# A change to a kernel

A Trainium2 kernel in Tile for eight cores. Each change is traced through the code before it is run; then its result is given, and at the end why.

## The inputs

From the reference program:

~~~python
kernel_name = 'mk_xattn_seq_d2_seqx_r4_8c29da'
~~~

The reference program's inputs, by name, type and shape, before any split over the cores:

~~~text
x: bfloat16 [2, 512, 320]
ctx_768: bfloat16 [2, 1024, 192]
L0_xattn_w_q: bfloat16 [320, 320]
L0_xattn_w_k: bfloat16 [192, 320]
L0_xattn_w_v: bfloat16 [192, 320]
L0_xattn_w_k_dis: bfloat16 [192, 320]
L0_xattn_w_v_dis: bfloat16 [192, 320]
L0_xattn_w_out: bfloat16 [320, 320]
L0_xattn_b_out: bfloat16 [320]
L1_xattn_Wq: bfloat16 [320, 320]
L1_xattn_Wk: bfloat16 [192, 320]
L1_xattn_Wv: bfloat16 [192, 320]
L1_xattn_Wo: bfloat16 [320, 320]
L1_xattn_bo: bfloat16 [320]
~~~

## The kernel

This version passes the check below.

~~~python
import concourse.bass as bass
from concourse import mybir
from concourse.kernels.custom_comms.operand import get_peer_info
from concourse.libnrt import PhysicalAddress, logical_to_physical_core_id
BF = mybir.dt.bfloat16
F32 = mybir.dt.float32
ALU = mybir.AluOpType
ACT = mybir.ActivationFunctionType
ET = mybir.EngineType
PS = bass.MemoryType.PSUM
EC = [(0, 112), (112, 112), (224, 96)]
N_KB = 8
SHIFT = 32.0
def input_shard_spec():
    return {
        "x": ("core_a", ("core_b", "hbm"), None),
        "ctx_768": ("core_a", None, None),
    }
def kernel(tc, ins, outs):
    nc = tc.nc
    out = outs[0]
    x, ctx = ins["x"], ins["ctx_768"]
    ctx0 = ctx[0, :, :]
    with (
        tc.tile_pool(name="const", bufs=1) as cp,
        tc.tile_pool(name="work", bufs=1) as wp,
        tc.tile_pool(name="pt", bufs=14) as ptp,
        tc.manual_schedule(),
    ):
        x_sb = cp.tile([128, 320], BF, name="x_sb")
        tok = cp.tile([128, 192], BF, name="tok")
        wq0 = cp.tile([112, 3, 320], BF, name="wq0")
        wkd = cp.tile([96, 2, 320], BF, name="wkd")
        wk0 = cp.tile([96, 2, 320], BF, name="wk0")
        wvd = cp.tile([96, 2, 320], BF, name="wvd")
        wv0 = cp.tile([96, 2, 320], BF, name="wv0")
        wout = cp.tile([80, 4, 320], BF, name="wout")
        ctx_sb = cp.tile([128, N_KB, 192], BF, name="ctx_sb")
        wk1 = cp.tile([96, 2, 384], BF, name="wk1")
        wq1 = cp.tile([112, 3, 384], BF, name="wq1")
        wv1 = cp.tile([96, 2, 320], BF, name="wv1")
        wo = cp.tile([128, 3, 320], BF, name="wo")
        b0 = cp.tile([128, 320], BF, name="b0")
        sel0 = cp.tile([128, 128], BF, name="sel0")
        v_sb = cp.tile([128, N_KB, 20, 17], BF, name="v_sb")
        kbd = cp.tile([80, 4, 2, 48], BF, name="kbd")
        vbd = cp.tile([80, 4, 2, 48], BF, name="vbd")
        def rows(eng, t, w):
            eng.dma_start(out=t[:, 0:2, 0:320], in_=w[0:224, :].rearrange("(c p) e -> p c e", p=112))
            eng.dma_start(out=t[0:96, 2, 0:320], in_=w[224:320, :])
        def dcs(eng, t, w):
            eng.dma_start(out=t[:, :, 0:320], in_=w[:, :].rearrange("(c p) e -> p c e", p=96))
        zero = cp.tile([128, 512], BF, name="zero")
        ones = cp.tile([128, 128], BF, name="ones")
        ident = cp.tile([128, 128], BF, name="ident")
        nc.vector.memset(zero[:], 0.0)
        nc.vector.memset(tok[64:128, :], 0.0)
        nc.vector.memset(tok[32:64, :], 0.0)
        nc.vector.memset(b0[:], 0.0)
        nc.sync.dma_start(out=x_sb[:], in_=x[0, :, :])
        nc.gpsimd.memset(ident[:], 1.0)
        nc.gpsimd.affine_select(out=ident[:], in_=ident[:], compare_op=ALU.is_equal, fill=0.0, base=0,
                                pattern=[[-1, 128]], channel_multiplier=1)
        nc.scalar.dma_start(out=tok[0:32, :], in_=ctx0[0:32, :])
        nc.scalar.dma_start(out=tok[32:48, :], in_=ctx0[1008:1024, :])
        rows(nc.sync, wq0, ins["L0_xattn_w_q"])
        dcs(nc.scalar, wkd, ins["L0_xattn_w_k_dis"])
        nc.scalar.preload_act_table_set("natural_log_exp_and_others")
        dcs(nc.sync, wk0, ins["L0_xattn_w_k"])
        dcs(nc.sync, wvd, ins["L0_xattn_w_v_dis"])
        dcs(nc.sync, wv0, ins["L0_xattn_w_v"])
        nc.sync.dma_start(out=wout[:], in_=ins["L0_xattn_w_out"][:, :].rearrange("(c p) e -> p c e", p=80))
        nc.sync.dma_start(out=ctx_sb[:], in_=ctx0.rearrange("(p b) c -> p b c", b=N_KB))
        dcs(nc.sync, wk1, ins["L1_xattn_Wk"])
        rows(nc.sync, wq1, ins["L1_xattn_Wq"])
        dcs(nc.sync, wv1, ins["L1_xattn_Wv"])
        mpar = cp.tile([80, 2], F32, name="mpar")
        nc.gpsimd.memset(mpar[:], 1.0)
        nc.gpsimd.affine_select(out=mpar[:, 1:2], in_=mpar[:, 1:2], compare_op=ALU.is_ge, fill=0.0, base=-40,
                                pattern=[[0, 1]], channel_multiplier=1)
        nc.gpsimd.affine_select(out=mpar[:, 0:1], in_=mpar[:, 0:1], compare_op=ALU.is_ge, fill=0.0, base=39,
                                pattern=[[0, 1]], channel_multiplier=-1)
        b16 = cp.tile([96, 6], BF, name="b16")
        nc.gpsimd.memset(b16[:], 2.0)
        nc.gpsimd.memset(b16[:, 2:3], 1.0)
        nc.gpsimd.memset(b16[:, 5:6], 1.0)
        nc.gpsimd.affine_select(out=b16[:], in_=b16[:], compare_op=ALU.is_ge, fill=0.0, base=0,
                                pattern=[[-16, 6]], channel_multiplier=1)
        nc.gpsimd.affine_select(out=b16[:], in_=b16[:], compare_op=ALU.is_ge, fill=0.0, base=15,
                                pattern=[[16, 6]], channel_multiplier=-1)
        mq = cp.tile([128, 8], F32, name="mq")
        nc.gpsimd.memset(mq[:], 1.0)
        nc.gpsimd.affine_select(out=mq[:], in_=mq[:], compare_op=ALU.is_ge, fill=0.0, base=0,
                                pattern=[[-16, 8]], channel_multiplier=1)
        nc.gpsimd.affine_select(out=mq[:], in_=mq[:], compare_op=ALU.is_ge, fill=0.0, base=15,
                                pattern=[[16, 8]], channel_multiplier=-1)
        nc.gpsimd.dma_start(out=b0[0:1, :], in_=ins["L0_xattn_b_out"][:].unsqueeze(0))
        nc.gpsimd.dma_start(out=b0[1:2, :], in_=ins["L1_xattn_bo"][:].unsqueeze(0))
        w1o = ins["L1_xattn_Wo"]
        nc.gpsimd.dma_start(out=wo[0:64, 0, :], in_=w1o[0:64, :])
        nc.gpsimd.dma_start(out=wo[:, 1:3, :], in_=w1o[64:320, :].rearrange("(c p) e -> p c e", p=128))
        nc.vector.memset(kbd[:], 0.0)
        nc.vector.memset(ones[:], 1.0)
        nc.vector.memset(sel0[:], 0.0)
        nc.vector.memset(sel0[0:1, :], 1.0)
        nc.vector.memset(wk1[:, :, 320:384], 0.0)
        nc.vector.memset(wq1[:, :, 320:384], 0.0)
        nc.vector.memset(v_sb[:, :, :, 16:17], 1.0)
        xt = wp.tile([112, 3, 128], BF, name="xt")
        tokT = wp.tile([96, 2, 3, 16], BF, name="tokT")
        qt = wp.tile([80, 4, 128], BF, name="qt")
        e0t = wp.tile([96, 4, 128], BF, name="e0t")
        r0 = wp.tile([128, 4, 6], BF, name="r0")
        r16 = wp.tile([128, 4, 6, 16], BF, name="r16")
        p0 = wp.tile([96, 4, 128], BF, name="p0")
        vw = wp.tile([96, 4, 320], BF, name="vw")
        ctxT = wp.tile([96, 2, 1024], BF, name="ctxT")
        kt = wp.tile([128, 3, 1024], BF, name="kt")
        x1t = wp.tile([112, 3, 128], BF, name="x1t")
        qbd = wp.tile([128, 5, 4, 128], BF, name="qbd")
        x1b = wp.tile([128, 320], F32, name="x1b")
        def k1_mm(ps, m, h):
            for c in range(2):
                nc.tensor.matmul(ps[:], lhsT=wk1[:, c, m * 128:(m + 1) * 128],
                                 rhs=ctxT[:, c, h * 512:(h + 1) * 512], start=c == 0, stop=c == 1)
        def q1_mm(ps, m):
            for j, (e0, n) in enumerate(EC):
                nc.tensor.matmul(ps[:, 0:128], lhsT=wq1[0:n, j, m * 128:(m + 1) * 128], rhs=x1t[0:n, j, :],
                                 start=j == 0, stop=j == 2)
        def qbd_half(eng, ps, g, j0):
            hh = g % 2
            if eng is nc.scalar:
                for j in (j0, j0 + 1):
                    nc.scalar.mul(qbd[:, g, j, :], ps[:, 0:128], mq[:, hh * 4 + j:hh * 4 + j + 1])
            else:
                eng.tensor_tensor(qbd[:, g, j0:j0 + 2, :], ps[:, 0:128].unsqueeze(1).broadcast_to([128, 2, 128]),
                                  mq[:, hh * 4 + j0:hh * 4 + j0 + 2].unsqueeze(2).broadcast_to([128, 2, 128]),
                                  op=ALU.mult)
        def ctx_tr(ps, h):
            for i in range(4):
                for c in range(2):
                    nc.tensor.transpose(ps[:, c, i, :], ctx_sb[:, 4 * h + i, c * 96:(c + 1) * 96], ident[:])
        with tc.tile_pool(name="psF", bufs=8, space=PS) as psF:
            def bank(shape, dt=F32):
                return psF.tile(shape, dt, name="f", tag="f")
            junk = bank([128, 512])
            def warm(n, cols=512):
                for _ in range(n):
                    nc.tensor.matmul(junk[:, 0:cols], lhsT=zero[:, 0:128], rhs=zero[:, 0:cols], start=True, stop=True)
            warm(4)
            xps = [bank([112, 2, 128], BF), bank([96, 1, 128], BF)]
            for j, (e0, n) in enumerate(EC):
                nc.tensor.transpose(xps[j // 2][0:n, j % 2, :], x_sb[:, e0:e0 + n], ident[:])
            nc.vector.tensor_copy(xt[:, 0:2, :], xps[0][:])
            nc.scalar.copy(xt[0:96, 2, :], xps[1][:, 0, :])
            warm(3, 256)
            def q0_half(hf):
                qps = bank([80, 2, 128])
                for i in range(2):
                    m = 2 * hf + i
                    for j, (e0, n) in enumerate(EC):
                        nc.tensor.matmul(qps[:, i, :], lhsT=wq0[0:n, j, m * 80:(m + 1) * 80], rhs=xt[0:n, j, :],
                                         start=j == 0, stop=j == 2)
                if hf == 0:
                    nc.scalar.copy(qt[:, 0:2, :], qps[:])
                else:
                    nc.vector.tensor_copy(qt[:, 2:4, :], qps[:])
            q0_half(0)
            tps = bank([96, 2, 128], BF)
            for c in range(2):
                nc.tensor.transpose(tps[:, c, :], tok[:, c * 96:(c + 1) * 96], ident[:])
            nc.vector.tensor_copy(tokT[:], tps[:, :, 0:48].rearrange("p c (s t) -> p c s t", t=16))
            q0_half(1)
            def tok_proj(wdis, wan, ms):
                ps = bank([80, 2, 3, 16])
                for w, ts in ((wdis, slice(0, 3, 2)), (wan, slice(1, 2))):
                    for i, m in enumerate(ms):
                        for c in range(2):
                            nc.tensor.matmul(ps[:, i, ts, :], lhsT=w[:, c, m * 80:(m + 1) * 80],
                                             rhs=tokT[:, c, ts, :], start=c == 0, stop=c == 1)
                return ps
            def spread(eng, bd, hf, ps):
                ms = slice(2 * hf, 2 * hf + 2)
                ps = ps[:].rearrange("p m s t -> p m (s t)")
                if eng is nc.scalar:
                    nc.scalar.copy(bd[0:40, ms, 0, :], ps[0:40])
                    nc.scalar.mul(bd[:, ms, 1, :], ps, mpar[:, 1:2])
                else:
                    eng.tensor_tensor(bd[:, ms, :, :], ps.unsqueeze(2).broadcast_to([80, 2, 2, 48]),
                                      mpar[:].unsqueeze(1).unsqueeze(3).broadcast_to([80, 2, 2, 48]), op=ALU.mult)
            spread(nc.vector, kbd, 0, tok_proj(wkd, wk0, (0, 1)))
            spread(nc.scalar, kbd, 1, tok_proj(wkd, wk0, (2, 3)))
            vps = [tok_proj(wvd, wv0, (0, 1)), tok_proj(wvd, wv0, (2, 3))]
            for hf in range(2):
                spread(nc.vector, vbd, hf, vps[hf])
            for hf in range(2):
                s = bank([96, 2, 128])
                for i in range(2):
                    m = 2 * hf + i
                    nc.tensor.matmul(s[:, i, :], lhsT=kbd[:, m, :, :], rhs=qt[:, m, :], start=True, stop=True)
                nc.scalar.activation(e0t[:, 2 * hf:2 * hf + 2, :], s[:], ACT.Exp, scale=float(40 ** -0.5))
            def ctx_tr(h, c, eng):
                cps = bank([96, 4, 128], BF)
                for i in range(4):
                    nc.tensor.transpose(cps[:, i, :], ctx_sb[:, 4 * h + i, c * 96:(c + 1) * 96], ident[:])
                (nc.scalar.copy if eng is nc.scalar else eng.tensor_copy)(ctxT[:, c, 512 * h:512 * h + 512], cps[:])
            def vw_block(m):
                ps = bank([96, 320])
                nc.tensor.matmul(ps[:], lhsT=vbd[:, m, :, :], rhs=wout[:, m, :], start=True, stop=True)
                nc.scalar.copy(vw[:, m, :], ps[:])
            def l_half(hf):
                l = bank([128, 2, 6])
                for i in range(2):
                    nc.tensor.matmul(l[:, i, :], lhsT=e0t[:, 2 * hf + i, :], rhs=b16[:], start=True, stop=True)
                with nc.allow_low_precision("bf16 softmax normaliser"):
                    nc.vector.reciprocal(r0[:, 2 * hf:2 * hf + 2, :], l[:])
                nc.vector.tensor_copy(r16[:, 2 * hf:2 * hf + 2, :, :],
                                      r0[:, 2 * hf:2 * hf + 2, :].unsqueeze(3).broadcast_to([128, 2, 6, 16]))
            vw_block(0)
            ctx_tr(0, 0, nc.vector)
            l_half(0)
            l_half(1)
            vw_block(1)
            x1ps = [bank([112, 2, 128]), bank([96, 1, 128])]
            def x1_mm(lhs, rhs, first=False, last=False):
                for j, (e0, n) in enumerate(EC):
                    nc.tensor.matmul(x1ps[j // 2][0:n, j % 2, :], lhsT=lhs(e0, n), rhs=rhs, start=first and j != 1,
                                     stop=last and j != 0, skip_group_check=True)
            for hf in range(2):
                rb = bank([96, 2, 128])
                for i in range(2):
                    nc.tensor.matmul(rb[:, i, :], lhsT=r16[:, 2 * hf + i, :, :], rhs=ident[:], start=True, stop=True)
                nc.vector.tensor_tensor(p0[:, 2 * hf:2 * hf + 2, :], e0t[:, 2 * hf:2 * hf + 2, :], rb[:], op=ALU.mult)
            vw_block(2)
            vw_block(3)
            x1_mm(lambda e0, n: x_sb[:, e0:e0 + n], ident[:], first=True)
            x1_mm(lambda e0, n: b0[:, e0:e0 + n], sel0[:])
            ctx_tr(0, 1, nc.scalar)
            for m in range(4):
                x1_mm(lambda e0, n: vw[:, m, e0:e0 + n], p0[:, m, :], last=m == 3)
            kp = bank([128, 512])
            k1_mm(kp, 0, 0)
            nc.vector.tensor_copy(x1t[:, 0:2, :], x1ps[0][:])
            nc.scalar.copy(x1t[0:96, 2, :], x1ps[1][:, 0, :])
            nc.scalar.copy(kt[:, 0, 0:512], kp[:])
            q1 = [bank([128, 128]), bank([128, 128])]
            q1_mm(q1[0], 0)
            q1_mm(q1[1], 0)
            qbd_half(nc.vector, q1[0], 0, 0)
            qbd_half(nc.scalar, q1[1], 0, 2)
        with tc.tile_pool(name="psS", bufs=2, space=PS, reuse_waits="tile") as psS:
            psX = tc.tile_pool(name="psX", bufs=2, space=PS, reuse_waits="tile")
            pools = [psX.__enter__()]
            def mbank(shape, dt=F32):
                return pools[-1].tile(shape, dt, name="m", tag="m")
            def ctx_half(c):
                ps = mbank([96, 4, 128], BF)
                for i in range(4):
                    nc.tensor.transpose(ps[:, i, :], ctx_sb[:, 4 + i, c * 96:(c + 1) * 96], ident[:])
                nc.vector.tensor_copy(ctxT[:, c, 512:1024], ps[:])
            def k_half(m, h):
                ps = mbank([128, 512])
                k1_mm(ps, m, h)
                nc.vector.tensor_copy(kt[:, m, h * 512:(h + 1) * 512], ps[:])
            def v_block(kb, eng):
                ps = mbank([128, 320])
                for c in range(2):
                    nc.tensor.matmul(ps[:], lhsT=ctxT[:, c, kb * 128:(kb + 1) * 128], rhs=wv1[:, c, :],
                                     start=c == 0, stop=c == 1)
                eng.tensor_copy(v_sb[:, kb, :, 0:16], ps[:].rearrange("p (h d) -> p h d", d=16))
            def q_chunk(m, gs):
                ps = mbank([128, 128])
                q1_mm(ps, m)
                for g in gs:
                    qbd_half(nc.vector, ps, g, 0)
                    qbd_half(nc.vector, ps, g, 2)
            def residual():
                ps = mbank([128, 320])
                nc.tensor.matmul(ps[:], lhsT=ident[:], rhs=x_sb[:], start=True, stop=False)
                nc.tensor.matmul(ps[:], lhsT=ones[:], rhs=b0[:], start=False, stop=False)
                for m in range(4):
                    nc.tensor.matmul(ps[:], lhsT=p0[:, m, :], rhs=vw[:, m, :], start=False, stop=m == 3)
                nc.vector.tensor_copy(x1b[:], ps[:])
            V, G = nc.vector, nc.vector
            side = [
                [lambda: ctx_half(0), lambda: ctx_half(1), lambda: k_half(0, 1)],
                [lambda: q_chunk(0, (1,)), lambda: v_block(0, G), lambda: v_block(1, V)],
                [lambda: v_block(2, G), lambda: v_block(3, V), lambda: v_block(4, G), lambda: v_block(5, V)],
                [lambda: v_block(6, G), lambda: v_block(7, V), lambda: k_half(1, 0)],
                [lambda: q_chunk(1, (2, 3)), lambda: k_half(1, 1)],
                [lambda: residual()],
                [lambda: q_chunk(2, (4,))],
                [lambda: k_half(2, 0), lambda: k_half(2, 1)],
            ]
            units = [(g, kb) for g in range(5) for kb in range(N_KB)]
            o_bf = wp.tile([128, 20, 16], BF, name="o_bf")
            rl = wp.tile([128, 20], F32, name="rl")
            ot = wp.tile([128, 3, 128], BF, name="ot")
            och = [(0, 64), (64, 128), (192, 128)]
            o = None
            def finish_group(g):
                hs = slice(4 * g, 4 * g + 4)
                nc.vector.reciprocal(rl[:, hs], o[:, hs, 16])
                nc.vector.tensor_tensor(o_bf[:, hs, :], o[:, hs, 0:16],
                                        rl[:, hs].unsqueeze(2).broadcast_to([128, 4, 16]), op=ALU.mult)
                ch = {0: 0, 2: 1, 4: 2}.get(g)
                if ch is not None:
                    c0, n = och[ch]
                    t = mbank([128, 128], BF)
                    nc.tensor.transpose(t[0:n, :], o_bf[:].rearrange("p h d -> p (h d)")[:, c0:c0 + n], ident[:])
                    nc.vector.tensor_copy(ot[0:n, ch, :], t[0:n, :])
            def pv(tile_units, p):
                nonlocal o
                if o is None:
                    psX.__exit__(None, None, None)
                    psO = tc.tile_pool(name="psO", bufs=1, space=PS, reuse_waits="tile")
                    o = psO.__enter__().tile([128, 20, 17], F32, name="o")
                    psM = tc.tile_pool(name="psM", bufs=1, space=PS, reuse_waits="tile")
                    pools[:] = [psO, psM, psM.__enter__()]
                for i, (g, kb) in enumerate(tile_units):
                    for j in range(4):
                        nc.tensor.matmul(o[:, 4 * g + j, :], lhsT=p[:, i, j, :], rhs=v_sb[:, kb, 4 * g + j, :],
                                         start=g == 0 and kb == 0 and j == 0, stop=kb == 7 and j == 3,
                                         skip_group_check=True)
                    if kb == N_KB - 1:
                        finish_group(g)
            sizes = [1] + [3] * 13
            pend = []
            pos = 0
            for t, n in enumerate(sizes):
                us = units[pos:pos + n]
                pos += n
                s = psS.tile([128, 3, 4, 128], F32, name="s", tag="s")
                for i, (g, kb) in enumerate(us):
                    nc.tensor.matmul(s[:, i, :, :], lhsT=kt[:, g // 2, kb * 128:(kb + 1) * 128], rhs=qbd[:, g, :, :],
                                     start=True, stop=True)
                p = ptp.tile([128, 3, 4, 128], BF, name="p")
                nc.scalar.activation(p[:, 0:n, :, :], s[:, 0:n, :, :], ACT.Exp, scale=0.25, bias=-SHIFT)
                pend.append((us, p))
                for f in side[t] if t < len(side) else ():
                    f()
                while len(pend) > (1 if t > 7 else 9 - t if t > 4 else 9):
                    pv(*pend.pop(0))
            while pend:
                pv(*pend.pop(0))
            fin = mbank([128, 320])
            for ch, (c0, n) in enumerate(och):
                nc.tensor.matmul(fin[:], lhsT=ot[0:n, ch, :], rhs=wo[0:n, ch, :], start=ch == 0, stop=ch == 2)
            mine = wp.tile([128, 320], BF, name="mine")
            nc.vector.tensor_tensor(mine[:], fin[:], x1b[:], op=ALU.add)
            pools[1].__exit__(None, None, None)
            pools[0].__exit__(None, None, None)
        every = wp.tile([128, 8, 320], BF, name="every")
        nc.gpsimd.memset(every[:], 0.0)
        out_v = out.rearrange("b (r p) e -> p (b r) e", p=128)
        with tc.collective(replica_groups=[list(range(8))], shared_outs=[every[:]], sems=1) as cc:
            for arm in tc.SwitchCoreId([ET.Pool], n=128):
                rank = arm.logical % 8
                root = arm.logical - rank
                def pa_of(r):
                    return PhysicalAddress.from_phys(
                        logical_to_physical_core_id(root + r, arm.node_id_4, trn_type="TRN2"), node_id=arm.node_id_4)
                if rank == 0:
                    cc.wait_entry_barrier(synchronizes=[every[:]])
                    inc = sum(bin(get_peer_info(pa_of(r), arm.pa).peer_dma_mask).count("1") for r in range(1, 8))
                    cc.wait_inc(cc.sems[0], inc, acquire=[every[:]])
                else:
                    peer = get_peer_info(arm.pa, pa_of(0))
                    cc.remote_dma(every[:, rank, :], mine[:], remote_sem=cc.sems[0], pid=peer.peer_pid,
                                  routing_id=peer.peer_routing_id, dma_engine_mask=peer.peer_dma_mask)
        nc.sync.dma_start(out=out_v[:, 0, :], in_=mine[:])
        nc.scalar.dma_start(out=out_v[:, 1:8, :], in_=every[:, 1:8, :])
~~~

## The check

Each version is built for the chip and then run in the instruction-level simulator with its race detector on. The run must end, and the outputs must be finite and agree with the reference within bounds. A version can fail by a data race, a semaphore race, a deadlock, NaN or inf, wrong values, a read of memory that it has not written, or a refusal by the build. The simulator fills memory that was never written with NaN and refuses most reads of bytes that still belong to an earlier tile. Tile gives a tile its slot at its first write; tiles of one tag take their slots in the order in which the code first writes them, while other ready work may be reordered; a deadlock over slots is found when the kernel is built. The race detector takes semaphore waits and drains, with what follows from them, as order. Queue order serves between TensorE's matmuls and transposes, except in the row-tile case below; on another engine it does not order a compute instruction's write after an earlier compute instruction's read, whatever the distance. It also counts as data races, when nothing orders them, two engines on one PSUM bank and 32-partition quadrant, reads included; two matmuls from different row tiles of one tiling mode into one bank and quadrant; and two Pool instructions in which different Q7 cores both read or both write the same 16 partitions, the cores being counted from each operand's start partition. A wait on an engine's compute instruction covers its earlier compute instructions. Most reads of SBUF or PSUM bytes last written under another tensor's name are refused, padding included.

## Change 1, to the kernel above

~~~diff
--- before.py
+++ after.py
@@ -57,16 +57,16 @@
         nc.vector.memset(tok[64:128, :], 0.0)
         nc.vector.memset(tok[32:64, :], 0.0)
         nc.vector.memset(b0[:], 0.0)
+        nc.scalar.preload_act_table_set("natural_log_exp_and_others")
         nc.sync.dma_start(out=x_sb[:], in_=x[0, :, :])
+        nc.gpsimd.dma_start(out=tok[0:32, :], in_=ctx0[0:32, :])
+        nc.gpsimd.dma_start(out=tok[32:48, :], in_=ctx0[1008:1024, :])
         nc.gpsimd.memset(ident[:], 1.0)
         nc.gpsimd.affine_select(out=ident[:], in_=ident[:], compare_op=ALU.is_equal, fill=0.0, base=0,
                                 pattern=[[-1, 128]], channel_multiplier=1)
-        nc.scalar.dma_start(out=tok[0:32, :], in_=ctx0[0:32, :])
-        nc.scalar.dma_start(out=tok[32:48, :], in_=ctx0[1008:1024, :])
         rows(nc.sync, wq0, ins["L0_xattn_w_q"])
         dcs(nc.scalar, wkd, ins["L0_xattn_w_k_dis"])
-        nc.scalar.preload_act_table_set("natural_log_exp_and_others")
-        dcs(nc.sync, wk0, ins["L0_xattn_w_k"])
+        dcs(nc.scalar, wk0, ins["L0_xattn_w_k"])
         dcs(nc.sync, wvd, ins["L0_xattn_w_v_dis"])
         dcs(nc.sync, wv0, ins["L0_xattn_w_v"])
         nc.sync.dma_start(out=wout[:], in_=ins["L0_xattn_w_out"][:, :].rearrange("(c p) e -> p c e", p=80))
@@ -127,19 +127,6 @@
             for j, (e0, n) in enumerate(EC):
                 nc.tensor.matmul(ps[:, 0:128], lhsT=wq1[0:n, j, m * 128:(m + 1) * 128], rhs=x1t[0:n, j, :],
                                  start=j == 0, stop=j == 2)
-        def qbd_half(eng, ps, g, j0):
-            hh = g % 2
-            if eng is nc.scalar:
-                for j in (j0, j0 + 1):
-                    nc.scalar.mul(qbd[:, g, j, :], ps[:, 0:128], mq[:, hh * 4 + j:hh * 4 + j + 1])
-            else:
-                eng.tensor_tensor(qbd[:, g, j0:j0 + 2, :], ps[:, 0:128].unsqueeze(1).broadcast_to([128, 2, 128]),
-                                  mq[:, hh * 4 + j0:hh * 4 + j0 + 2].unsqueeze(2).broadcast_to([128, 2, 128]),
-                                  op=ALU.mult)
-        def ctx_tr(ps, h):
-            for i in range(4):
-                for c in range(2):
-                    nc.tensor.transpose(ps[:, c, i, :], ctx_sb[:, 4 * h + i, c * 96:(c + 1) * 96], ident[:])
         with tc.tile_pool(name="psF", bufs=8, space=PS) as psF:
             def bank(shape, dt=F32):
                 return psF.tile(shape, dt, name="f", tag="f")
@@ -153,7 +140,7 @@
                 nc.tensor.transpose(xps[j // 2][0:n, j % 2, :], x_sb[:, e0:e0 + n], ident[:])
             nc.vector.tensor_copy(xt[:, 0:2, :], xps[0][:])
             nc.scalar.copy(xt[0:96, 2, :], xps[1][:, 0, :])
-            warm(3, 256)
+            warm(5, 128)
             def q0_half(hf):
                 qps = bank([80, 2, 128])
                 for i in range(2):
@@ -216,26 +203,29 @@
                     nc.vector.reciprocal(r0[:, 2 * hf:2 * hf + 2, :], l[:])
                 nc.vector.tensor_copy(r16[:, 2 * hf:2 * hf + 2, :, :],
                                       r0[:, 2 * hf:2 * hf + 2, :].unsqueeze(3).broadcast_to([128, 2, 6, 16]))
-            vw_block(0)
-            ctx_tr(0, 0, nc.vector)
-            l_half(0)
-            l_half(1)
-            vw_block(1)
             x1ps = [bank([112, 2, 128]), bank([96, 1, 128])]
             def x1_mm(lhs, rhs, first=False, last=False):
                 for j, (e0, n) in enumerate(EC):
                     nc.tensor.matmul(x1ps[j // 2][0:n, j % 2, :], lhsT=lhs(e0, n), rhs=rhs, start=first and j != 1,
                                      stop=last and j != 0, skip_group_check=True)
+            x1_mm(lambda e0, n: x_sb[:, e0:e0 + n], ident[:], first=True)
+            x1_mm(lambda e0, n: b0[:, e0:e0 + n], sel0[:])
+            l_half(0)
+            vw_block(0)
+            l_half(1)
+            vw_block(1)
             for hf in range(2):
                 rb = bank([96, 2, 128])
                 for i in range(2):
                     nc.tensor.matmul(rb[:, i, :], lhsT=r16[:, 2 * hf + i, :, :], rhs=ident[:], start=True, stop=True)
                 nc.vector.tensor_tensor(p0[:, 2 * hf:2 * hf + 2, :], e0t[:, 2 * hf:2 * hf + 2, :], rb[:], op=ALU.mult)
-            vw_block(2)
-            vw_block(3)
-            x1_mm(lambda e0, n: x_sb[:, e0:e0 + n], ident[:], first=True)
-            x1_mm(lambda e0, n: b0[:, e0:e0 + n], sel0[:])
-            ctx_tr(0, 1, nc.scalar)
+                if hf == 0:
+                    vw_block(2)
+                    vw_block(3)
+            ctx_tr(0, 0, nc.scalar)
+            ctx_tr(0, 1, nc.vector)
+            ctx_tr(1, 0, nc.scalar)
+            ctx_tr(1, 1, nc.vector)
             for m in range(4):
                 x1_mm(lambda e0, n: vw[:, m, e0:e0 + n], p0[:, m, :], last=m == 3)
             kp = bank([128, 512])
@@ -246,34 +236,31 @@
             q1 = [bank([128, 128]), bank([128, 128])]
             q1_mm(q1[0], 0)
             q1_mm(q1[1], 0)
-            qbd_half(nc.vector, q1[0], 0, 0)
-            qbd_half(nc.scalar, q1[1], 0, 2)
+            nc.scalar.mul(qbd[:, 0, 3, :], q1[1][:, 0:128], mq[:, 3:4])
+            nc.vector.tensor_tensor(qbd[:, 0, 0:3, :], q1[0][:, 0:128].unsqueeze(1).broadcast_to([128, 3, 128]),
+                                    mq[:, 0:3].unsqueeze(2).broadcast_to([128, 3, 128]), op=ALU.mult)
         with tc.tile_pool(name="psS", bufs=2, space=PS, reuse_waits="tile") as psS:
             psX = tc.tile_pool(name="psX", bufs=2, space=PS, reuse_waits="tile")
             pools = [psX.__enter__()]
             def mbank(shape, dt=F32):
                 return pools[-1].tile(shape, dt, name="m", tag="m")
-            def ctx_half(c):
-                ps = mbank([96, 4, 128], BF)
-                for i in range(4):
-                    nc.tensor.transpose(ps[:, i, :], ctx_sb[:, 4 + i, c * 96:(c + 1) * 96], ident[:])
-                nc.vector.tensor_copy(ctxT[:, c, 512:1024], ps[:])
             def k_half(m, h):
                 ps = mbank([128, 512])
                 k1_mm(ps, m, h)
                 nc.vector.tensor_copy(kt[:, m, h * 512:(h + 1) * 512], ps[:])
-            def v_block(kb, eng):
+            def v_block(kb):
                 ps = mbank([128, 320])
                 for c in range(2):
                     nc.tensor.matmul(ps[:], lhsT=ctxT[:, c, kb * 128:(kb + 1) * 128], rhs=wv1[:, c, :],
                                      start=c == 0, stop=c == 1)
-                eng.tensor_copy(v_sb[:, kb, :, 0:16], ps[:].rearrange("p (h d) -> p h d", d=16))
+                nc.vector.tensor_copy(v_sb[:, kb, :, 0:16], ps[:].rearrange("p (h d) -> p h d", d=16))
             def q_chunk(m, gs):
                 ps = mbank([128, 128])
                 q1_mm(ps, m)
                 for g in gs:
-                    qbd_half(nc.vector, ps, g, 0)
-                    qbd_half(nc.vector, ps, g, 2)
+                    hh = g % 2 * 4
+                    nc.vector.tensor_tensor(qbd[:, g, :, :], ps[:].unsqueeze(1).broadcast_to([128, 4, 128]),
+                                            mq[:, hh:hh + 4].unsqueeze(2).broadcast_to([128, 4, 128]), op=ALU.mult)
             def residual():
                 ps = mbank([128, 320])
                 nc.tensor.matmul(ps[:], lhsT=ident[:], rhs=x_sb[:], start=True, stop=False)
@@ -281,16 +268,19 @@
                 for m in range(4):
                     nc.tensor.matmul(ps[:], lhsT=p0[:, m, :], rhs=vw[:, m, :], start=False, stop=m == 3)
                 nc.vector.tensor_copy(x1b[:], ps[:])
-            V, G = nc.vector, nc.vector
             side = [
-                [lambda: ctx_half(0), lambda: ctx_half(1), lambda: k_half(0, 1)],
-                [lambda: q_chunk(0, (1,)), lambda: v_block(0, G), lambda: v_block(1, V)],
-                [lambda: v_block(2, G), lambda: v_block(3, V), lambda: v_block(4, G), lambda: v_block(5, V)],
-                [lambda: v_block(6, G), lambda: v_block(7, V), lambda: k_half(1, 0)],
-                [lambda: q_chunk(1, (2, 3)), lambda: k_half(1, 1)],
+                [lambda: k_half(0, 1)],
+                [lambda: q_chunk(0, (1,)), lambda: v_block(0)],
+                [lambda: v_block(1), lambda: v_block(2)],
+                [lambda: v_block(3), lambda: v_block(4)],
+                [lambda: v_block(5), lambda: v_block(6)],
+                [lambda: v_block(7), lambda: q_chunk(1, (2, 3))],
+                [lambda: k_half(1, 0)],
+                [lambda: k_half(1, 1)],
                 [lambda: residual()],
                 [lambda: q_chunk(2, (4,))],
-                [lambda: k_half(2, 0), lambda: k_half(2, 1)],
+                [lambda: k_half(2, 0)],
+                [lambda: k_half(2, 1)],
             ]
             units = [(g, kb) for g in range(5) for kb in range(N_KB)]
             o_bf = wp.tile([128, 20, 16], BF, name="o_bf")
@@ -339,7 +329,8 @@
                 pend.append((us, p))
                 for f in side[t] if t < len(side) else ():
                     f()
-                while len(pend) > (1 if t > 7 else 9 - t if t > 4 else 9):
+                lag = (9, 9, 9, 9, 9, 9, 6, 5, 4, 3, 2)
+                while len(pend) > (lag[t] if t < len(lag) else 1):
                     pv(*pend.pop(0))
             while pend:
                 pv(*pend.pop(0))
~~~

### Trace

1. Hunks in order.
 - Preamble: the activation table preload moves ahead of the DMAs. The two `tok` loads move from the scalar queue to gpsimd, ahead of the `ident` memset. `wk0` moves from sync to scalar.
 - Helpers: `qbd_half` and the first `ctx_tr` are deleted.
 - Warm: `warm(3, 256)` becomes `warm(5, 128)`, on bank `junk`.
 - First PSUM phase (tag "f", 8 banks): `x1ps` and its first two passes move up, before `l_half`; the `vw_block` calls are reordered; all four `ctx_tr(h, c, eng)` are done here.
 - `qbd` group 0: scalar takes j=3 and vector takes j=0..2.
 - Second phase: `ctx_half` goes, `v_block` loses its engine argument, and `q_chunk` does one four-head multiply per group.
 - `side` is spread from 8 entries to 12.
 - The lag before `pv` becomes the tuple `lag`.

2. Preamble. Does the gpsimd load of `tok[32:48, :]` still follow `nc.vector.memset(tok[32:64, :], 0.0)`? The memset precedes it in the code, and Tile tracks the overlapping write and inserts the semaphore. Rows 0:32 come from the other load and rows 48:128 from memsets, so the transpose of `tok[:, c * 96:(c + 1) * 96]` reads only written bytes. A plain copy is legal on the gpsimd queue. `wk0` is still written by its two-dimensional rearranged load before `tok_proj` reads it. Nothing is left open here.

3. Deleted helpers. Is a name still used after deletion? The group-0 code uses direct `nc.scalar.mul` and `nc.vector.tensor_tensor`, and `q_chunk` uses its own multiply. `ctx_tr(0, 0, nc.scalar)` resolves to the three-argument definition inside the psF block. `V, G` are gone, and so are their uses in `side`.

4. `warm(5, 128)`: writes `junk[:, 0:128]` from `zero[:, 0:128]`, both within bounds. `junk` has no reader.

5. Early `x1ps`. Do two accumulation groups disturb each other? For j=0 `start` is True, which on the bank clears the bits in all four quadrants that 112 rows touch. For j=1 `start` is False, so it overwrites clear columns 128:256. For j=2 `start` is True on the second bank. The second pass adds `b0` by `sel0`, whose row 0 is ones, so only bias row 0 enters. The later passes with `vw` and `p0` add. The matmuls in between (`l`, `vw`, `rb`, `ctx_tr`) go to other banks, because two live tiles never share one. The Trainium skill, on the PSUM page, says a `first_mm` clears only its own bank and quadrants, so the open group survives.

6. Slots of tag "f". `x1ps` holds two of eight for longer. The six others rotate through `l`, `vw0`, `l`, `vw1`, `rb`, `vw2`, `vw3`, `rb`, four `cps` and `kp`, then `q1` twice. Each has one evacuation that depends only on earlier work: `l` on `reciprocal`, `vw` on `nc.scalar.copy`, `rb` on `tensor_tensor`. `rb` for hf=0 needs `r16` from `l_half(0)`, and `p0` needs `e0t`, both written earlier. No wait points forward.

7. `ctx_tr(h, c, eng)` for h=1: it reads `ctx_sb[:, 4..7, ...]` and writes `ctxT[:, c, 512:1024]`, the same bytes that `ctx_half` wrote. `k1_mm(kp, 0, 0)` reads `ctxT[:, c, 0:512]` after h=0, both c.

8. `qbd` group 0. `mq[:, 3:4]` scales `q1[1]` into j=3, and `mq[:, 0:3]` scales `q1[0]` into j=0..2. The two engines read different banks. All four j are written. In `q_chunk`, g=1 gives hh=4 and `mq[:, 4:8]`; g=2 gives 0; the shapes are [128, 4, 128] throughout.

9. `side` against its readers. In the loop body the `s` matmul at trip t is emitted first, reading `kt[:, g // 2, kb * 128:(kb + 1) * 128]`, and only afterwards `for f in side[t]...: f()`. So an entry at t serves trip t+1 at the earliest. `sizes = [1] + [3] * 13` gives these first units: t=0 at 0, t=1 at 1, t=2 at 4, t=3 at 7, t=4 at 10, t=5 at 13, t=6 at 16, t=7 at 19, t=11 at 31, t=12 at 34, t=13 at 37.
 - t=2 has units 4, 5, 6 = (0,4), (0,5), (0,6), needing `kt[:, 0, 512:]`. `k_half(0, 1)` is in `side[0]`, which is early enough.
 - t=3 has units 7, 8, 9, of which 8 and 9 are (1,0) and (1,1). `q_chunk(0, (1,))` is in `side[1]`.
 - t=6 has units 16, 17, 18 = (2,0), (2,1), (2,2). `qbd` group 2 comes from `side[5]`. `kt[:, 1, 0:384]` must come from `k_half(1, 0)`.

10. Which entry holds `k_half(1, 0)`? Counting the new list: 0 `k_half(0, 1)`; 1 `q_chunk`, v0; 2 v1, v2; 3 v3, v4; 4 v5, v6; 5 v7, `q_chunk(1, (2, 3))`; 6 `k_half(1, 0)`; 7 `k_half(1, 1)`; 8 `residual`. It is entry 6, run after the t=6 scores are emitted. Does anything earlier write `kt[:, 1, :]`? The only writers are the `nc.scalar.copy(kt[:, 0, 0:512], kp[:])` line and `k_half`; there is no memset of `kt`. So the matmul of unit 16 reads `kt[:, 1, 0:128]` before any write in program order.

11. Could scheduling rescue it? A read coded before the write makes the later copy a write-after-read, so Tile orders the copy after the matmul, on every schedule. `wp` has `bufs=1` and no earlier tile lent these bytes, so they are memory never written, filled with NaN.

12. The same recurs at t=7: units 19 to 21 are (2,3), (2,4), (2,5). Blocks 4 and 5 read `kt[:, 1, 512:768]`, while `k_half(1, 1)` is in `side[7]`, again after the read. For g=4, t=11 has unit 32 = (4,0) with `k_half(2, 0)` in `side[10]`, and t=12 has unit 36 = (4,4) with `k_half(2, 1)` in `side[11]`; those are in time. `q_chunk(2, (4,))` in `side[9]` is in time too.

13. Lag. At t=6 `len(pend)` is 7 against 6, so the first `pv` pops there and closes `psX`. By then v0..v7 are all emitted. At most nine or so `p` tiles live against 14. `psO` and `psM` take one bank each beside six for `psS`. No cycle is found.

14. Weighing. The only fault found is the misplaced `k_half(1, 0)`, with its sibling `k_half(1, 1)`. It is certain on every schedule and precedes any output. The read of unwritten `kt` comes first; NaN in the scores would be its consequence. The forecast is a failure by a read of never-written memory, with NaN as the nearest other label.

Verdict before the run: it reads memory that it has not written, or goes out of bounds (chance of passing: 3 in 100).

### Result

The version read memory that it had not written, or went out of bounds.

~~~text
concourse.bass_interp.WorkerFailure: Worker process crashed during simulation: 1 (exit code 1), 2 (exit code 1), 3 (exit code 1), 4 (exit code 1), 5 (exit code 1), 6 (exit code 1), 7 (exit code 1), 8 (exit code 1)
Worker 1 raised RuntimeError: Attempt to read data for sbuf tensor kt_182 (id: 39) accessed memory that's uninitialized
(The other workers' errors are in this exception's `raised`, and on stderr.)
~~~

## Trying a fix

Steps 10 and 12 found this: `kt_182` is `kt`, whose columns `kt[:, 1, 0:128]` unit 16 reads at t=6, before `side[6]` writes them. `k_half(1, 0)` must stand in `side[5]` and `k_half(1, 1)` in `side[6]`; merging the first into entry 5 moves both.

~~~diff
--- before.py
+++ after.py
@@ -275,6 +275,5 @@
                 [lambda: v_block(3), lambda: v_block(4)],
                 [lambda: v_block(5), lambda: v_block(6)],
-                [lambda: v_block(7), lambda: q_chunk(1, (2, 3))],
-                [lambda: k_half(1, 0)],
+                [lambda: v_block(7), lambda: q_chunk(1, (2, 3)), lambda: k_half(1, 0)],
                 [lambda: k_half(1, 1)],
                 [lambda: residual()],
~~~

Both halves of `kt[:, 1, :]` are now coded before units 16 and 20 read them. Later entries move one trip earlier, so `k_half(2, 0)` and `k_half(2, 1)` keep ample lead. All `v_block` calls still precede the first `pv`, and `k_half(1, 1)` uses `psX` before it closes at t=6. `residual` now follows in `psM`, with its inputs long written. A hidden fault in the simulator's later part is the remaining, small risk. Chance of passing: 92 in 100.

The patched version passed the check.

The run passed, so the score matmuls of trips 6 and 7 now find `kt[:, 1, :]` written; the patched version was not run on a chip. The patch cures the fault and adds no order beyond what the reads need. Entry 5 now holds three pieces and `side` has eleven entries, so the change's even spread is slightly given up. Entries 5 and 6 are the latest places for the two halves, not the only ones: `k_half(1, 0)` could stand in `side[4]` instead, since `ctxT` is complete by then.

## Why change 1 failed

The deciding rule is the program order in the code: each trip emits its score matmuls before it runs `for f in side[t]`, so an entry first serves the next trip. Before the change, `k_half(1, 0)` and `k_half(1, 1)` stood in `side[3]` and `side[4]`, ahead of trips 6 and 7.

A chip would be harmed too (not run): the scores of units 16 to 18, 20 and 21 would be formed from whatever bytes lay in `kt`.

The trace in hindsight. The forecast was right, by the true cause. Step 10 decided it, and step 12 named the sibling `k_half(1, 1)`.

The crash came during simulation, so the build had finished; a deadlock over slots is found when the kernel is built, so this bears out step 13's "No cycle is found" and step 6's slot rotation. That run stopped at the read and did not test the later values. The patched version ran to the end and passed, with the change's other hunks in place.

To carry over. When a list of side work spread over loop trips is re-dealt, compute for each entry the first trip whose reads need its output, and remember that work run after a trip's reads serves the next trip at the earliest.
